# A change to a kernel

A Trainium2 kernel in raw Bass. Each change is traced through the code before it is run; then its result is given, and at the end why.

## The inputs

From the reference program:

~~~python
kernel_name = 'mk_recurrent_d2_jaxref_r8_3ac51d'
~~~

The reference program's inputs, by name, type and shape:

~~~text
L0_attn_x: float32 [8, 512, 128]
L0_attn_W: float32 [128, 384]
L0_attn_b: float32 [384]
L0_ffn_ln_g: float32 [128]
L0_ffn_ln_b: float32 [128]
L0_ffn_aw1: float32 [128, 512]
L0_ffn_ab1: float32 [512]
L0_ffn_aw2: float32 [512, 128]
L0_ffn_ab2: float32 [128]
L0_ffn_gate_w: float32 [128, 6]
L0_ffn_gate_b: float32 [6]
L0_ffn_ew1: float32 [6, 128, 256]
L0_ffn_eb1: float32 [6, 256]
L0_ffn_ew2: float32 [6, 256, 128]
L0_ffn_eb2: float32 [6, 128]
L0_ffn_gens: float32 [4, 128, 128]
L0_ffn_gc_w: float32 [256, 1]
L0_ffn_gc_b: float32 [1]
L1_attn_Mq: float32 [128, 512]
L1_attn_Mk: float32 [128, 512]
L1_attn_Mv: float32 [128, 128]
L1_ffn_Wg: float32 [128, 8]
L1_ffn_bg: float32 [8]
L1_ffn_W1: float32 [8, 128, 512]
L1_ffn_b1: float32 [8, 512]
L1_ffn_W2: float32 [8, 512, 128]
L1_ffn_b2: float32 [8, 128]
~~~

## The kernel

This version passes the check below. Parts that the changes do not touch are left out, as marked.

~~~python
from contextlib import ExitStack
import concourse.bass as bass
from concourse import mybir
F32 = mybir.dt.float32
F32R = mybir.dt.float32r
ALU = mybir.AluOpType
ACT = mybir.ActivationFunctionType
AX = mybir.AxisListType
P = 128
EPS = 1e-5
BIG = 3.0e38
TAYLOR = 12
SQUARE = 4
def recurrent_d2_kernel(nc, x, W, b, ln_g, ln_b, aw1, ab1, aw2, ab2, gate_w, gate_b, ew1, eb1, ew2, eb2,
                        gens, gc_w, gc_b, Mq, Mk, Mv, Wg, bg, W1, b1, W2, b2, out):
    B, T, D = x.shape
    TT = T // P
    NT = B * TT
    AC = aw1.shape[1] // P
    E0, H0 = ew1.shape[0], ew1.shape[2]
    EC = H0 // P
    E1, H1 = W1.shape[0], W1.shape[2]
    HC = H1 // P
    G = gens.shape[0]
    HEADS = 8
# ... lines 26 to 35 left out
    with ExitStack() as ctx:
# ... lines 37 to 43 left out
        x_all = sb("x_all", [P, NT, D])
# ... lines 45 to 51 left out
        xn_all = sb("xn_all", [P, NT, D])
        xn2T = sb("xn2T", [P, B * T])
        oh_all = sb("oh_all", [P, NT, E1])
# ... lines 55 to 57 left out
        half_neg = sb("half_neg", [P, NT])
        s_all = sbe("s_all", [P, NT, D])
# ... lines 60 to 86 left out
        bn = sbe("bn", [P, NT, 6])
        mv_st = sbe("mv_st", [P, NT, 2])
        ve = sbe("ve", [P, NT])
        rs1 = sbe("rs1", [P, NT])
        rs2 = sbe("rs2", [P, NT])
# ... lines 92 to 115 left out
        def _(sp):
# ... lines 117 to 142 left out
            for m, src in enumerate((Mq, Mk)):
# ... lines 144 to 152 left out
        def _(pool):
# ... lines 154 to 182 left out
        def _(pe):
# ... lines 184 to 195 left out
        def _(act):
# ... lines 197 to 199 left out
        def _(dve):
# ... lines 201 to 204 left out
            dve.wait_ge(bias_ok, NT)
            for t in range(NT):
# ... lines 207 to 234 left out
        def sbf(name, shape, dt=F32):
            return first.enter_context(nc.sbuf_tensor(name, shape, dt))
# ... lines 237 to 269 left out
        def _(pool):
            with pool.Fori(0, LOOPS) as i:
# ... lines 272 to 285 left out
        def phase1(eng, batch):
            with eng.Fori(0, LOOPS - 1) as i:
# ... lines 288 to 293 left out
        def _(pe):
# ... lines 295 to 335 left out
            def batch(bt, par, more, rounds):
                def after(i):
# ... lines 338 to 350 left out
                after(1)
# ... lines 352 to 382 left out
                after(3)
# ... lines 384 to 388 left out
                after(5)
                values(0)
                scores(3)
                after(7)
                turn(2)
                values(1)
                after(8)
                turn(3)
                values(2)
                after(9)
# ... lines 399 to 411 left out
        def _(act):
# ... lines 413 to 438 left out
        def _(dve):
# ... lines 440 to 476 left out
            def batch(bt, par, more, rounds):
                def after(i):
# ... lines 479 to 482 left out
                after(1)
# ... lines 484 to 509 left out
                after(3)
# ... lines 511 to 515 left out
                after(5)
                store_values(0)
                top(3)
                after(7)
                store_turned(2)
                store_values(1)
                after(8)
                store_turned(3)
                store_values(2)
                after(9)
# ... lines 526 to 534 left out
        def _(sp):
# ... lines 536 to 589 left out
        def _(pool):
# ... lines 591 to 593 left out
            for m, (hi_, lo_) in enumerate(((mq_hi, mq_lo), (mk_hi, mk_lo))):
                pool.tensor_copy(hi_[:, :, :, :], m_raw[:, m]).then_inc(m_hi, 1)
            pool.wait_ge(m_hi, 2)
            for m, (hi_, lo_) in enumerate(((mq_hi, mq_lo), (mk_hi, mk_lo))):
                pool.tensor_tensor(lo_[:, :, :, :], m_raw[:, m], hi_[:, :, :, :].bitcast(F32), ALU.subtract)\
                    .then_inc(m_lo, 1)
            with pool.Fori(0, B) as bt:
# ... lines 601 to 605 left out
        def _(pe):
# ... lines 607 to 625 left out
            def batch_products(bt, follow):
                xb = xn2T[:, bass.ds(bt * T, T)]
                def up(n):
# ... lines 629 to 631 left out
                    for i, (w, x_) in enumerate(((w_u1_hi, xb_hi), (w_u1_hi, xb_lo), (w_u1_lo, xb_hi))):
# ... lines 633 to 635 left out
                def down(n):
                    pe.wait_ge(f_h, bt * CH + n + 1 + NU)
                    if n < AC:
                        dst, w, first, last = psum[4], w_a2[:, n, :], n == 0, n == AC - 1
                        if first:
                            pe.wait_ge(f_ab, bt + 1)
                    else:
                        e, c = (n - AC) // EC, (n - AC) % EC
                        dst, w, first, last = psum[5 + e % 2], w_e2[:, n - AC, :], c == 0, c == EC - 1
                        if first:
                            pe.wait_ge(f_ea, bt * E0 + e + 1)
                    for t in range(TT):
                        mm = pe.matmul(dst[:, t * P:(t + 1) * P], hid[n % NU][:, t * P:(t + 1) * P], w,
                                       start=(first and t == 0), stop=last, skip_group_check=True)
# ... lines 650 to 680 left out
            with pe.Fori(1, B) as bt:
# ... lines 682 to 686 left out
        def _(act):
# ... lines 688 to 722 left out
            with act.Fori(1, B - 1) as bt:
# ... lines 724 to 729 left out
        def _(dve):
# ... lines 731 to 740 left out
            def chain(base):
                k = [0]
                def step(ins, last=False):
# ... lines 744 to 804 left out
                dve.wait_ge(f_lg, bt * 2 + 1)
                dve.tensor_scalar(lgT[0:E0, :], psum[7][0:E0, :], gate_bc[:, 0:1], None, ALU.add).then_inc(f_lgs, 1)
                dve.wait_ge(f_lg, bt * 2 + 2)
                step(dve.tensor_copy(lg0[:, :, :], psum[7][:, :].rearrange("p (t q) -> p t q", t=TT)[:, :, 0:E0]))
                def best(scores, m, oh):
                    step(dve.tensor_reduce(m[:, :], scores, AX.X, ALU.max))
                    step(dve.tensor_tensor(tie[:, :, :], scores, b3(m[:, :]), ALU.is_equal))
                    step(dve.tensor_tensor(tie[:, :, :], tie[:, :, :], rev[:, :, 0:E0], ALU.mult))
                    step(dve.tensor_reduce(w1t[:, :], tie[:, :, :], AX.X, ALU.max))
                    step(dve.tensor_tensor(oh[:, :, :], tie[:, :, :], b3(w1t[:, :]), ALU.is_equal))
                best(lg0[:, :, :], m1, oh1)
                step(dve.scalar_tensor_tensor(lg0[:, :, :], oh1[:, :, :], -BIG, lg0[:, :, :], ALU.mult, ALU.add))
                best(lg0[:, :, :], m2, oh2)
                dve.tensor_tensor(dm[:, :], m2[:, :], m1[:, :], ALU.subtract).then_inc(f_dm, 1)
                if follow:
                    gate_mix(bt - 1, step)
                dve.wait_ge(f_th, bt + 1)
                step(dve.tensor_scalar(w2t[:, :], th[:, :], 0.5, 0.5, ALU.mult, ALU.add))
                step(dve.tensor_scalar(w1t[:, :], th[:, :], -0.5, 0.5, ALU.mult, ALU.add))
                step(dve.tensor_tensor(oh1[:, :, :], oh1[:, :, :], b3(w1t[:, :]), ALU.mult))
                step(dve.tensor_tensor(oh2[:, :, :], oh2[:, :, :], b3(w2t[:, :]), ALU.mult))
                dve.tensor_tensor(wf[:, :, :], oh1[:, :, :], oh2[:, :, :], ALU.add).then_inc(f_w, 1)
                if follow:
                    finish(bt - 1, step)
                dve.wait_ge(f_wT, bt + 1)
                dve.tensor_copy(wT[0:E0, :], psum[7][0:E0, :]).then_inc(f_wTs, 1)
                if follow:
                    next_norm(bt - 1)
                def take_expert(e):
                    dve.wait_ge(f_dn, bt * CH + AC + (e + 1) * EC + NU)
                    if e:
                        dve.wait_ge(f_ea, bt * E0 + e + 2)
                    for t in range(TT):
                        y = psum[5 + e % 2][:, t * P:(t + 1) * P]
                        if e:
                            ins = dve.scalar_tensor_tensor(acc[:, t, :], y, wf[:, t, e:e + 1], acc[:, t, :],
                                                           ALU.mult, ALU.add)
                        else:
                            ins = dve.tensor_scalar(acc[:, t, :], y, wf[:, t, 0:1], None, ALU.mult)
                    ins.then_inc(f_ea, 1)
                take_expert(0)
                dve.wait_ge(f_dn, bt * CH + AC + NU)
                dve.tensor_tensor(abel[:, :, :], psum[4][:, :].rearrange("p (t d) -> p t d", t=TT),
                                  ab2_bc[:, :].unsqueeze(1).broadcast_to([P, TT, D]), ALU.add).then_inc(f_ab, 1)
                take_expert(1)
                dve.wait_ge(f_b, bt + 1)
                dve.wait_ge(f_ea, bt * E0 + 4)
                dve.tensor_tensor(acc[:, :, :], acc[:, :, :], psum[7][:, :].rearrange("p (t d) -> p t d", t=TT),
                                  ALU.add).then_inc(f_ba, 1)
                dve.wait_ge(f_ba, bt + 2)
                take_expert(2)
                take_expert(3)
                if follow:
                    next_scores(bt - 1)
                take_expert(4)
                if follow:
                    next_route(bt - 1, step)
                if more:
                    rest_of_x(bt + 1)
                take_expert(5)
                dve.wait_ge(f_ea, bt * E0 + E0 + 2)
                step(dve.tensor_tensor(ta[:, :, :], abel[:, :, :],
                                       gc_bc[:, 0:1, :].broadcast_to([P, TT, D]), ALU.mult))
                step(dve.tensor_tensor(tb[:, :, :], acc[:, :, :],
                                       gc_bc[:, 1:2, :].broadcast_to([P, TT, D]), ALU.mult))
                step(dve.tensor_tensor(ta[:, :, :], ta[:, :, :], tb[:, :, :], ALU.add))
                step(dve.tensor_tensor(tb[:, :, :], acc[:, :, :], abel[:, :, :], ALU.subtract))
                dve.tensor_reduce(gz[:, :], ta[:, :, :], AX.X, ALU.add).then_inc(f_gz, 1)
                return k[0]
            first = batch_steps(0, 0, False)
            per = first + FOLLOW
            with dve.Fori(1, B - 1) as bt:
                assert batch_steps(bt, bt * per + (first - per), True) == per
            batch_steps(B - 1, (B - 1) * per + (first - per), True, False)
            step, _ = chain(first + (B - 1) * per)
            gate_mix(B - 1, step)
            finish(B - 1, step)
            next_norm(B - 1)
# ... lines 883 to 890 stand in the diff
        zero = sb("zero", [P, D])
        tri = sb("tri", [P, P])
        ones = sb("ones", [P, P])
        thr = sb("thr", [P, NT])
        blk_no = sb("blk_no", [P, NB])
        cnt = sb("cnt", [P, E1])
        nblk, end, beg = (sb(n, [P, E1]) for n in ("nblk", "end", "beg"))
        slot_f = sb("slot_f", [P, NT])
        slot = sb("slot", [P, NT], mybir.dt.uint32)
        ex_f = sb("ex_f", [P, NB])
        ex = sb("ex", [P, NB], mybir.dt.int32)
        ld_b = sem("ld_b")
        t_cst = sem("t_cst")
        t_z = sem("t_z")
        t_mm = sem("t_mm")
        t_c = sem("t_c")
        t_slot = sem("t_slot")
        t_ex = sem("t_ex")
        t_sc = sem("t_sc")
        NS = 3
        ST = HEADS * TT
        SH = ST // 2
        HH = HEADS // 2
        TH = T // 2
        LO_LAG = 2
        LAG = 5
        PB = 8
        hi = [sb(f"hi{i}", [P, 2, HH, HEADS, HT], F32R) for i in range(2)]
        ql = [sb(f"ql{i}", [P, HH, HEADS, HT], F32R) for i in range(2)]
        xp_hi, xp_lo = ([sb(f"{n}{i}", [P, TH], F32R) for i in range(2)] for n in ("xp_hi", "xp_lo"))
        vt = sb("vt", [P, TT, HEADS, VD])
        vt_next = sb("vt_next", [P, TT, HEADS, VD])
        oT = sb("oT", [P, T])
        pb = [sb(f"pb{i}", [P, T]) for i in range(PB)]
        view = lambda i, a, n: pb[i][:, a * n * E1:(a + 1) * n * E1]
        run, off = (view(PB - 1, a, NT).rearrange("p (e t) -> p e t", e=E1) for a in range(2))
        gtk, reset = (view(PB - 2, a, NT).rearrange("p (e t) -> p e t", e=E1) for a in range(2))
        leb = view(PB - 3, 0, NB).rearrange("p (k e) -> p k e", e=E1)
        vs = [sb(f"vs{i}", [P, D]) for i in range(PB)]
        nmx, zz, rz = (sb(n, [P, PB]) for n in ("nmx", "zz", "rz"))
        xd = sb("xd", [P, HEADS, 2, HT])
        s1 = sb("s1", [P, NT, D])
        part = lambda a, n: xn_all[:, a:a + n, :]
        row = lambda a, n=1: part(a, n).rearrange("p a d -> p (a d)")
        xg = [row(0), row(1)]
        xgT = row(2)
        ys = [row(3), row(4)]
        hs, hT = row(5, HC), row(5 + HC, HC)
        yg, th3, ob = (part(5 + 2 * HC + i * TT, TT) for i in range(3))
        slot_b = sb("slot_b", [P, TT], mybir.dt.uint32)
        n_xd = sem("n_xd")
        n_V = sem("n_V")
        n_Vs = sem("n_Vs")
        n_vt = sem("n_vt")
        n_qk = sem("n_qk")
        n_xh = sem("n_xh")
        n_xl = sem("n_xl")
        n_hi = sem("n_hi")
        n_lo = sem("n_lo")
        n_s = sem("n_s")
        n_mx = sem("n_mx")
        n_e = sem("n_e")
        n_rz = sem("n_rz")
        n_vs = sem("n_vs")
        n_av = sem("n_av")
        n_oT = sem("n_oT")
        n_T = sem("n_T")
        n_s1 = sem("n_s1")
        m_ld = [sem(f"m_ld{i}") for i in range(2)]
        m_T = sem("m_T")
        m_Ts = sem("m_Ts")
        m_up = sem("m_up")
        m_hs = sem("m_hs")
        m_hT = sem("m_hT")
        m_h = sem("m_h")
        m_dn = sem("m_dn")
        m_y = sem("m_y")
        m_st = [sem(f"m_st{i}") for i in range(2)]
        g_sl = sem("g_sl")
        g_y = sem("g_y")
        g_th = sem("g_th")
        g_c = sem("g_c")
        g_o = sem("g_o")
        g_st = sem("g_st")
        PAIR_AT, HEADS_AT, V_AT = (0, 1, 3, 5, 7, 9, 11, 12), 7, (SH + 8, SH + 10)
        pair_of = {hb * SH + i: hb * HEADS + g for hb in range(2) for g, i in enumerate(PAIR_AT)}
        PAIRS = 2 * HEADS
        pair_bank = lambda p: psum[(3, 5)[p % 2]]
        SCORE, HEADS_T, V_NEXT = range(3)
        RING = []
        for n in range(ST):
            RING.append((SCORE, n))
            if n % SH == HEADS_AT:
                RING.append((HEADS_T, n // SH))
            if n in V_AT:
                RING.append((V_NEXT, V_AT.index(n)))
        assert len(RING) % NS == 0
        ring_bank = lambda what, num: psum[RING.index((what, num)) % NS]
        def made(what, num, first, last):
            return not (what == HEADS_T and num == 0 and first or what == V_NEXT and last)
        def ring_free(eng, bt, what, num, kind, last):
            q = RING.index((what, num)) - NS
            while q >= 0 and not made(*RING[q], kind == NONE, last):
                q -= NS
            what, num = RING[q]
            b = -1 if q < 0 else 0
            if what == SCORE:
                eng.wait_ge(n_e, bt * ST + b * ST + num + 1 + NS)
            elif what == V_NEXT:
                eng.wait_ge(n_Vs, bt * 2 + b * 2 + 2 + num + 1)
# ... lines 1001 to 1025 stand in the diff
            return bass.ds(half * TH, TH)
        SPLIT_AT = 8
        @blk.gpsimd
        def _(pool):
            pool.wait_ge(f_x1, B)
            pool.wait_ge(f_dn, B * CH + NU)
            pool.wait_ge(f_s3, B + 2)
            pool.memset(zero[:, :], 0.0).then_inc(t_z, 1)
            pool.memset(ones[:, :], 1.0).then_inc(t_cst, 1)
            pool.memset(reset[:, :, :], 1.0).then_inc(t_cst, 1)
            pool.iota(thr[:, :], pattern=[[P, NT]], base=0, channel_multiplier=0,
                      allow_small_or_imprecise_dtypes=True).then_inc(t_cst, 1)
            pool.iota(blk_no[:, :], pattern=[[1, NB]], base=0, channel_multiplier=0,
                      allow_small_or_imprecise_dtypes=True).then_inc(t_cst, 1)
            pool.wait_ge(t_cst, 4)
            pool.memset(reset[:, :, 0:1], 0.0).then_inc(t_cst, 1)
            pool.affine_select(out=tri[:, :], in_=ones[:, :], compare_op=ALU.is_gt, fill=0.0, base=0,
                               pattern=[[1, P]], channel_multiplier=-1).then_inc(t_cst, 1)
            def sum_up(k, part):
                rows = bass.ds(k * TT, TT)
                if part == 0:
                    pool.wait_ge(g_th, k * 2 + 2)
                    pool.wait_ge(g_st, k * 16 + 16)
                    pool.tensor_tensor(ob[:, :, :], th3[:, :, :], yg[:, :, :], ALU.mult).then_inc(g_c, 1)
                elif part == 1:
                    pool.wait_ge(n_s1, k * 2 + 3)
                    pool.wait_ge(g_c, k * 2 + 1)
                    pool.tensor_tensor(ob[:, :, :], ob[:, :, :], s1[:, rows, :], ALU.mult).then_inc(g_c, 1)
                else:
                    pool.wait_ge(g_c, k * 2 + 2)
                    pool.tensor_tensor(ob[:, :, :], ob[:, :, :], x_all[:, rows, :], ALU.add).then_inc(g_o, 1)
            def body(bt, kind, last):
                for n in range(ST):
                    if kind == NONE:
                        if n == 0:
                            pool.wait_ge(t_slot, 1)
                            pool.wait_ge(t_z, 1 + 16)
                        for g in (0, 1) if n == 0 else (n + 1,) if n + 1 < NT else ():
                            pool.indirect_dma_start(
                                out=x_sorted, out_offset=bass.IndirectOffsetOnAxis(ap=slot[:, g:g + 1], axis=0),
# ... lines 1066 to 1091 stand in the diff
        @blk.tensor
        def _(pe):
            pe.wait_ge(t_cst, 6)
            pe.wait_ge(f_s3, B + 2)
            pe.wait_ge(f_oh3, B)
            for i, w in enumerate((tri, ones)):
                mm = pe.matmul(psum[4][:, i * E1 * NT:(i + 1) * E1 * NT], w[:, :], oh_all[:, :, :].rearrange("p t e -> p e t"),
                               start=True, stop=True)
            mm.then_inc(t_mm, 1)
            def pair(bank, g, par):
                for i, (w_hi, w_lo) in enumerate(((mq_hi, mq_lo), (mk_hi, mk_lo))):
                    for j, (w, x_) in enumerate(((w_hi, xp_hi), (w_hi, xp_lo), (w_lo, xp_hi))):
                        mm = pe.matmul(bank[:, i * TH:(i + 1) * TH], w[:, g, :, :].rearrange("p a k -> p (a k)"),
                                       x_[par][:, :], start=(j == 0), stop=(j == 2))
                mm.then_inc(n_qk, 1)
            def v_part(bank, v):
                for j in range(HH):
                    mm = pe.matmul(bank[:, j * P:(j + 1) * P], xd[:, v * HH + j, :, :].rearrange("p a k -> p (a k)"),
                                   mv[:, :], start=True, stop=True)
                mm.then_inc(n_V, 1)
            def turn_heads(bank, t):
                pe.wait_ge(n_oT, t + 1)
                for h in range(HH):
                    mm = pe.transpose(bank[:, h * P:(h + 1) * P], oT[:, h * P:(h + 1) * P], ident[:, :])
                mm.then_inc(n_T, 1)
            def value(bt, n):
                h, m = n % ST // TT, n % TT
                pe.wait_ge(n_vs, bt * ST + n + 1 + PB)
                if n % SH == 0:
                    pe.wait_ge(n_oT, bt * 2 + n // SH + 1)
                for c in range(TT):
                    mm = pe.matmul(psum[7][c * 2 * VD:(c + 1) * 2 * VD, h % HH * P:(h % HH + 1) * P],
                                   vs[n % PB][:, c * 2 * VD:(c + 1) * 2 * VD], pb[n % PB][:, c * P:(c + 1) * P],
                                   start=(n % SH == 0), stop=(m == TT - 1), skip_group_check=True)
                mm.then_inc(n_av, 1)
            pe.wait_ge(n_xd, 1)
            pe.wait_ge(m_lo, 2)
            for v in range(2):
                v_part(pair_bank(v), v)
            pe.wait_ge(n_xl, 1)
            for g in range(HEADS):
                if g < 2:
                    pe.wait_ge(n_Vs, g + 1)
                else:
                    pe.wait_ge(n_lo, g - 1)
                pair(pair_bank(g), g, 0)
            def body(bt, kind, last):
                def score(n):
                    h, m = n // TT, n % TT
                    if n % SH == 0:
                        pe.wait_ge(n_lo, bt * PAIRS + HEADS * (n // SH + 1))
                    ring_free(pe, bt, SCORE, n, kind, last)
                    bank = ring_bank(SCORE, n)
                    par, h = h // HH, h % HH
                    keys = hi[par][:, 1, h, 2 * m:2 * m + 2, :].rearrange("p a k -> p (a k)")
                    for i, q in enumerate((hi[par][:, 0, h, :, :], ql[par][:, h, :, :])):
                        mm = pe.matmul(bank[:, :], keys, q.rearrange("p g k -> p (g k)"),
                                       start=(i == 0), stop=(i == 1))
                    mm.then_inc(n_s, 1)
                def next_pair(p):
                    if p % HEADS == 0:
                        pe.wait_ge(n_xl, bt * 2 + p // HEADS + 2)
                    pe.wait_ge(n_lo, bt * PAIRS + HEADS + p - 1)
                    pair(pair_bank(p), p % HEADS, 1 - p // HEADS)
                def next_v(v):
                    ring_free(pe, bt, V_NEXT, v, kind, last)
                    pe.wait_ge(n_xd, bt + 2)
                    v_part(ring_bank(V_NEXT, v), v)
                def heads_back(hb):
                    ring_free(pe, bt, HEADS_T, hb, kind, last)
                    turn_heads(ring_bank(HEADS_T, hb), bt * 2 + hb)
                def block(j, stage):
                    k = (bt - 1) * BB + j
                    if stage == XT:
                        n, per = uses(j)
                        pe.wait_ge(m_ld[j % 2], 16 * (n + 1) + 16 * per * (bt - 1))
                        pe.wait_ge(m_y, k + (2 if j == 0 else 1))
                        pe.transpose(psum[6][:, 0:P], xg[j % 2][:, :], ident[:, :]).then_inc(m_T, 1)
# ... lines 1170 to 1175 left out
                    elif stage == HTR:
# ... lines 1177 to 1180 left out
                    else:
                        e = pe.value_load(ex[0:1, bass.ds(k, 1)], min_val=0, max_val=E1 - 1)
                        pe.wait_ge(m_h, k + 2)
                        if j == BB - 1:
# ... lines 1185 to 1192 left out
                for n in range(ST):
                    first = n % SH == 0
                    with_value = not (kind == NONE and n < LAG)
                    if not first:
                        score(n)
                    if with_value and n % SH != LAG:
                        value(bt, n - LAG)
                    if n in pair_of and not (last and n >= SH):
# ... lines 1201 to 1203 left out
                    if n in V_AT and not last:
                        next_v(V_AT.index(n))
                    if n % SH == HEADS_AT and not (kind == NONE and n < SH):
                        heads_back(n // SH)
                    if with_value and n % SH == LAG:
                        value(bt, n - LAG)
                    for j, stage in turns.get(2 * n, []) + turns.get(2 * n + 1, []) if kind == BLOCKS else []:
                        block(j, stage)
            layer1(pe, body)
            for n in range(-LAG, 0):
                value(B, n)
            pe.wait_ge(n_s1, B * 2)
            pe.wait_ge(n_lo, B * PAIRS)
            turn_heads(pair_bank(0), B * 2)
        @blk.scalar
        def _(act):
            act.sem_inc(n_e, NS)
            act.sem_inc(n_oT, 1)
            act.sem_inc(m_y, 2)
            act.sem_inc(m_h, 1)
            act.sem_inc(m_dn, 1)
            act.wait_ge(f_x1, B)
            act.wait_ge(f_dn, B * CH + NU)
            act.wait_ge(f_s3, B + 2)
            def tokens_twice(bt):
                act.wait_ge(n_V, bt * 2)
                act.activation(xd[:, :, :, :], xn2T[:, bass.ds(bt * T, T)].rearrange("p (j k) -> p j k", j=HEADS)
                               .unsqueeze(2).broadcast_to([P, HEADS, 2, HT]), ACT.Copy).then_inc(n_xd, 1)
            def round_pair(bank, par, g, done):
                act.wait_ge(n_qk, done + 1)
                act.activation(hi[par][:, :, :, g, :], bank[:, :].rearrange("p (s h k) -> p s h k", s=2, h=HH),
                               ACT.Copy).then_inc(n_hi, 1)
            def take_values(t):
                act.wait_ge(n_av, t * SH + PB)
                act.wait_ge(n_T, t)
                act.activation(oT[:, :], psum[7][:, :], ACT.Copy).then_inc(n_oT, 1)
            act.activation(xd[:, :, :, :], xn2T[:, 0:T].rearrange("p (j k) -> p j k", j=HEADS)
                           .unsqueeze(2).broadcast_to([P, HEADS, 2, HT]), ACT.Copy).then_inc(n_xd, 1)
            def round_tokens(half, par):
                act.activation(xp_hi[par][:, :], xn2T[:, half_tokens(half)], ACT.Copy).then_inc(n_xh, 1)
            for half in range(2):
                round_tokens(half, half)
            for g in range(HEADS):
                round_pair(pair_bank(g), 0, g, g)
            def body(bt, kind, last):
                def block(j, stage):
                    k = (bt - 1) * BB + j
                    if stage == XT:
                        act.wait_ge(m_T, k + 1 + 1)
                        act.wait_ge(m_up, k + 1)
                        act.activation(xgT[:, :], psum[6][:, 0:P], ACT.Copy).then_inc(m_Ts, 1)
                    elif stage == HTR:
                        e = act.value_load(ex[0:1, bass.ds(k, 1)], min_val=0, max_val=E1 - 1)
                        act.wait_ge(m_hT, k + 1 + 1)
                        act.wait_ge(m_dn, k + 1)
                        for c in range(HC):
                            ins = act.activation(hT[:, c * P:(c + 1) * P], psum[4][:, c * P:(c + 1) * P], ACT.Relu,
                                                 bias=cols[:, bass.ds(e * HC + (ROW_B1 + c), 1)], scale=1.0)
                        ins.then_inc(m_h, 1)
                def tanh_y(k):
                    act.wait_ge(g_y, (k + 1) * 16 * TT)
                    act.wait_ge(g_o, k + 1)
                    act.activation(th3[:, :, :], yg[:, :, :], ACT.Tanh, scale=0.5).then_inc(g_th, 1)
                    act.wait_ge(g_th, k * 2 + 1)
                    act.activation(th3[:, :, :], th3[:, :, :], ACT.Copy, bias=0.5, scale=0.5).then_inc(g_th, 1)
                for n in range(ST):
                    if n % SH == LAG - 1 and not (kind == NONE and n < SH):
                        take_values(bt * 2 + n // SH)
                    act.wait_ge(n_mx, bt * ST + n + 1)
                    act.wait_ge(n_av, bt * ST + n + 1)
                    act.activation(pb[n % PB][:, :], ring_bank(SCORE, n)[:, :], ACT.Exp,
                                   bias=nmx[:, n % PB:n % PB + 1], scale=1.0,
                                   accum_out=zz[:, n % PB:n % PB + 1]).then_inc(n_e, 1)
                    if n in pair_of and not (last and n >= SH):
                        p = pair_of[n]
                        round_pair(pair_bank(p), 1 - p // HEADS, p % HEADS, bt * PAIRS + HEADS + p)
                    if n == 2:
                        act.wait_ge(n_Vs, bt * 2 + 2)
                        act.wait_ge(n_vs, bt * ST + PB)
                        act.activation(vt[:, :, :, :], vt_next[:, :, :, :], ACT.Copy).then_inc(n_vt, 1)
                    if n == SH // 2 and not last:
                        tokens_twice(bt + 1)
                    if n % SH == SPLIT_AT and not last:
                        round_tokens(bt * 2 + n // SH + 2, n // SH)
# ... lines 1288 to 1295 stand in the diff
        def _(dve):
            dve.sem_inc(n_av, PB)
            dve.sem_inc(n_s1, 1)
            dve.sem_inc(n_T, 1)
            dve.sem_inc(m_hs, 1)
            dve.sem_inc(g_o, 1)
            dve.wait_ge(f_dn, B * CH + NU)
            dve.wait_ge(f_k3, B + 1)
            dve.wait_ge(t_cst, 6)
            dve.wait_ge(f_oh3, B)
            made = [0]
            def then(ins):
                ins.then_inc(t_c, 1)
                made[0] += 1
                dve.wait_ge(t_c, made[0])
            per_e = lambda a: a.unsqueeze(2).broadcast_to([P, E1, NT])
            et = lambda a: a[:, :, :].rearrange("p e t -> p (e t)")
            dve.wait_ge(t_mm, 1)
            pre = psum[4][:, 0:E1 * NT]
            tot = psum[4][:, E1 * NT:2 * E1 * NT]
            def counts():
                then(dve.tensor_tensor_scan(et(run), et(reset), tot, 0.0, ALU.mult, ALU.add))
                then(dve.tensor_tensor(et(off), et(run), tot, ALU.subtract))
                then(dve.tensor_tensor(et(off), et(off), pre, ALU.add))
                then(dve.tensor_copy(cnt[:, :], run[:, :, NT - 1]))
                then(dve.tensor_tensor(gtk[:, :, :], per_e(cnt[:, :]),
                                       thr[:, :].unsqueeze(1).broadcast_to([P, E1, NT]), ALU.is_gt))
            def first_blocks():
                then(dve.tensor_reduce(nblk[:, :], gtk[:, :, :], AX.X, ALU.add))
                then(dve.tensor_tensor_scan(end[:, :], ones[:, 0:E1], nblk[:, :], 0.0, ALU.mult, ALU.add))
                then(dve.tensor_tensor(beg[:, :], end[:, :], nblk[:, :], ALU.subtract))
                then(dve.tensor_scalar(beg[:, :], beg[:, :], float(P), None, ALU.mult))
            def slots():
                then(dve.tensor_tensor(off[:, :, :], off[:, :, :], per_e(beg[:, :]), ALU.add))
                then(dve.tensor_tensor(off[:, :, :], off[:, :, :], oh_all[:, :, :].rearrange("p t e -> p e t"),
                                       ALU.mult))
                then(dve.tensor_reduce(slot_f[:, :], off[:, :, :].rearrange("p e t -> p t e"), AX.X, ALU.add))
                dve.tensor_copy(slot[:, :], slot_f[:, :]).then_inc(t_slot, 1)
            def block_experts():
                then(dve.tensor_tensor(leb[:, :, :], end[:, :].unsqueeze(1).broadcast_to([P, NB, E1]),
                                       blk_no[:, :].unsqueeze(2).broadcast_to([P, NB, E1]), ALU.is_le))
                then(dve.tensor_reduce(ex_f[:, :], leb[:, :, :], AX.X, ALU.add))
                then(dve.tensor_scalar(ex_f[:, :], ex_f[:, :], float(E1 - 1), None, ALU.min))
                dve.tensor_copy(ex[:, :], ex_f[:, :]).then_inc(t_ex, 1)
            def store_v(bank, v, done):
                dve.wait_ge(n_V, done + 1)
                src = bank[:, :].rearrange("p (j m r d) -> p m j r d", j=HH, m=TT, r=2)
                for r in range(2):
                    ins = dve.tensor_copy(vt_next[r * HT:(r + 1) * HT, :, v * HH:(v + 1) * HH, :],
                                          src[r * HT:(r + 1) * HT, :, :, r, :])
                ins.then_inc(n_Vs, 1)
            def rest_of_pair(bank, par, g, done):
                dve.wait_ge(n_hi, done + 1)
                parts = bank[:, :].rearrange("p (s h k) -> p s h k", s=2, h=HH)
                dve.tensor_tensor(ql[par][:, :, g, :], parts[:, 0], hi[par][:, 0, :, g, :].bitcast(F32), ALU.subtract)
                low = hi[par][KS:P, 1, :, g, :]
                dve.tensor_tensor(low, parts[KS:P, 1], low.bitcast(F32), ALU.subtract).then_inc(n_lo, 1)
            def take_heads(bank, t):
                dve.wait_ge(n_T, t + 1)
                src = bank[:, :].rearrange("p (a b c j d) -> p b a c j d", a=2, b=2, c=TT, j=2)
                for half in range(2):
                    for j in range(2):
                        ins = dve.tensor_copy(
                            s1[half * HT:(half + 1) * HT, bass.ds(t * 2 - 2, 2), :]
                            .rearrange("p a (c j d) -> p a c j d", c=TT, j=2)[:, :, :, j, :],
                            src[j * HT:(j + 1) * HT, half, :, :, j, :])
                ins.then_inc(n_s1, 1)
            def rest_of_tokens(half, par):
                dve.wait_ge(n_xh, half + 1)
                dve.tensor_tensor(xp_lo[par][:, :], xn2T[:, half_tokens(half)], xp_hi[par][:, :].bitcast(F32),
                                  ALU.subtract).then_inc(n_xl, 1)
            for half in range(2):
                rest_of_tokens(half, half)
            for v in range(2):
                store_v(pair_bank(v), v, v)
            for g in range(HEADS):
                rest_of_pair(pair_bank(g), 0, g, g)
                if g in (1, 3, 5, 7):
                    (counts, first_blocks, slots, block_experts)[g // 2]()
            dve.wait_ge(ld_b, 16)
            def inverse(bt, n):
                dve.wait_ge(n_e, bt * ST + n + 1 + NS)
                dve.wait_ge(n_vs, bt * ST + n + 1)
                dve.reciprocal(rz[:, n % PB:n % PB + 1], zz[:, n % PB:n % PB + 1]).then_inc(n_rz, 1)
            def body(bt, kind, last):
                def maxima(n):
                    dve.wait_ge(n_s, bt * ST + n + 1)
                    dve.wait_ge(n_e, bt * ST + n + 1)
                    dve.tensor_reduce(nmx[:, n % PB:n % PB + 1], ring_bank(SCORE, n)[:, :], AX.X, ALU.max,
                                      negate=True).then_inc(n_mx, 1)
                def block(j, stage):
                    k = (bt - 1) * BB + j
                    if stage == UP:
                        dve.wait_ge(m_up, k + 1 + 1)
                        dve.wait_ge(m_hT, k + 1)
                        dve.tensor_copy(hs[:, :], psum[4][:, :]).then_inc(m_hs, 1)
                    elif stage == DN:
                        e = dve.value_load(ex[0:1, bass.ds(k, 1)], min_val=0, max_val=E1 - 1)
                        n, per = uses(j)
                        dve.wait_ge(m_st[j % 2], 16 * (n + 1) + 16 * per * (bt - 1))
                        dve.wait_ge(m_dn, k + 1 + 1)
                        dve.tensor_tensor(ys[j % 2][:, :], psum[6][:, 0:D],
                                          b2_bc[:, bass.ds(e, 1), :].rearrange("p a d -> p (a d)"), ALU.add)\
                           .then_inc(m_y, 1)
                for n in range(ST):
                    maxima(n)
                    if n > 1 or not kind == NONE:
                        inverse(bt, n - 2)
                    if n - LO_LAG in pair_of and n % SH >= LO_LAG and not (last and n >= SH):
                        p = pair_of[n - LO_LAG]
                        rest_of_pair(pair_bank(p), 1 - p // HEADS, p % HEADS, bt * PAIRS + HEADS + p)
                    if n % SH == SPLIT_AT + 2 and not last:
                        rest_of_tokens(bt * 2 + n // SH + 2, n // SH)
                    if n - 1 in V_AT and not last:
                        v = V_AT.index(n - 1)
                        if v == 0:
                            dve.wait_ge(n_vt, bt + 1)
                        store_v(ring_bank(V_NEXT, v), v, bt * 2 + 2 + v)
                    if n % SH == HEADS_AT + 1 and not (kind == NONE and n < SH):
                        take_heads(ring_bank(HEADS_T, n // SH), bt * 2 + n // SH)
                    for half in range(2):
                        for j, stage in turns.get(2 * n + half, []) if kind == BLOCKS else []:
                            block(j, stage)
            layer1(dve, body)
            for n in (-2, -1):
                inverse(B, n)
            take_heads(pair_bank(0), B * 2)
        @blk.sync
        def _(sp):
            sp.sem_inc(n_vs, PB)
            sp.sem_inc(g_st, 16)
            for par in range(2):
                sp.sem_inc(m_st[par], 16)
            for s_ in (m_T, m_up, m_hT):
                sp.sem_inc(s_, 1)
            sp.wait_ge(f_x1, B)
            sp.wait_ge(f_dn, B * CH + NU)
            sp.wait_ge(f_k3, B + 1)
            sp.wait_ge(f_s3, B + 2)
            sp.dma_start(b2_bc[:, :, :], b2.rearrange("e d -> (e d)").partition_broadcast(P)).then_inc(ld_b, 16)
            sp.wait_ge(t_z, 1)
            sp.dma_start(x_sorted.rearrange("(k p) d -> p k d", p=P), zero[:, :].unsqueeze(1).broadcast_to([P, NB, D]))\
              .then_inc(t_z, 16)
            sp.wait_ge(t_sc, 16 * NT)
# ... lines 1440 to 1446 stand in the diff
                    sp.dma_start(xg[j % 2][:, :], flat(xs_v[:, bass.ds(k, 1), :])).then_inc(m_ld[j % 2], 16)
                load(0)
                load(1)
                for j in range(BB):
                    k = (bt - 1) * BB + j
                    if j + 2 < BB:
                        load(j + 2)
                    sp.wait_ge(m_y, k + 1 + 2)
                    sp.dma_start(flat(ys_v[:, bass.ds(k, 1), :]), ys[j % 2][:, :]).then_inc(m_st[j % 2], 16)
            ov = out.rearrange("b (t p) d -> p (b t) d", p=P)
            with sp.Fori(0, B) as k:
                sp.wait_ge(g_o, k + 2)
                sp.dma_start(ov[:, bass.ds(k * TT, TT), :], ob[:, :, :]).then_inc(g_st, 16)
            sp.wait_ge(g_st, 16 * B + 16)
_INS = ['L0_attn_x', 'L0_attn_W', 'L0_attn_b', 'L0_ffn_ln_g', 'L0_ffn_ln_b', 'L0_ffn_aw1', 'L0_ffn_ab1', 'L0_ffn_aw2',
        'L0_ffn_ab2', 'L0_ffn_gate_w', 'L0_ffn_gate_b', 'L0_ffn_ew1', 'L0_ffn_eb1', 'L0_ffn_ew2', 'L0_ffn_eb2',
        'L0_ffn_gens', 'L0_ffn_gc_w', 'L0_ffn_gc_b', 'L1_attn_Mq', 'L1_attn_Mk', 'L1_attn_Mv', 'L1_ffn_Wg', 'L1_ffn_bg',
        'L1_ffn_W1', 'L1_ffn_b1', 'L1_ffn_W2', 'L1_ffn_b2']
_OUTS = [((8, 512, 128), 'float32')]
def kernel(**inputs):
    import numpy as _np
    import concourse.bacc as _bacc
    from concourse import mybir as _mybir
    from concourse.bass_utils import run_bass_kernel_spmd as _run
    nc = _bacc.Bacc("TRN2", target_bir_lowering=False, num_devices=1)
    arrays, args = {}, []
    for name in _INS:
        a = _np.ascontiguousarray(inputs[name])
        arrays[f"in_{name}_dram"] = a
        args.append(nc.dram_tensor(f"in_{name}_dram", a.shape, _mybir.dt.from_np(a.dtype), kind="ExternalInput").ap())
    for i, (shape, dtype) in enumerate(_OUTS):
        dt = _mybir.dt.from_np(_np.dtype(dtype))
        args.append(nc.dram_tensor(f"out_{i}_dram", shape, dt, kind="ExternalOutput").ap())
    recurrent_d2_kernel(nc, *args)
    r = _run(nc, [arrays], core_ids=[0])
    got = tuple(r.results[0][f"out_{i}_dram"] for i in range(len(_OUTS)))
    return got[0]
~~~

## The check

Each version is built for the chip and then run in the instruction-level simulator with its race detector on. The run must end, and the outputs must be finite and agree with the reference within bounds. A version can fail by a data race, a semaphore race, a deadlock, NaN or inf, wrong values, a read of memory that it has not written, or a refusal by the build. The simulator fills memory that was never written with NaN and refuses most reads of bytes that still belong to an earlier tile. The race detector takes semaphore waits and drains, with what follows from them, as order. Queue order serves between TensorE's matmuls and transposes, except in the row-tile case below; on another engine it does not order a compute instruction's write after an earlier compute instruction's read, whatever the distance. It also counts as data races, when nothing orders them, two engines on one PSUM bank and 32-partition quadrant, reads included; two matmuls from different row tiles of one tiling mode into one bank and quadrant; and two Pool instructions in which different Q7 cores both read or both write the same 16 partitions, the cores being counted from each operand's start partition. A wait on an engine's compute instruction covers its earlier compute instructions. Most reads of SBUF or PSUM bytes last written under another tensor's name are refused, padding included.

## Change 1, to the kernel above

~~~diff
--- before.py
+++ after.py
@@ -883,8 +883,9 @@
             next_scores(B - 1)
             next_route(B - 1, step)
         early.close()
-        NB = -(-(NT + E1 - 1) // 3) * 3
-        BB = NB // 3
+        BLOCK_BATCHES = 4
+        BB = -(-(NT + E1 - 1) // BLOCK_BATCHES)
+        NB = BB * BLOCK_BATCHES
         x_sorted = nc.dram_tensor("x_sorted", [NB * P, D], F32).ap()
         y_sorted = nc.dram_tensor("y_sorted", [NB * P, D], F32).ap()
         b2_bc = sb("b2_bc", [P, E1, D])
@@ -1001,25 +1002,33 @@
             else:
                 eng.wait_ge(n_s1, bt * 2 + b * 2 + num + 1)
         NONE, BLOCKS, SUMS = range(3)
-        GATHER_AT = (3, SH + 3)
-        SUM_AT = (10, SH + 10)
+        SUM_FROM = BLOCK_BATCHES + 1
+        SUM_STARTS = (0, 10, 20)
+        SUMS_PER = len(SUM_STARTS)
+        GATHER, TANH, ADD = 2, 7, 8
+        def sum_step(bt, kind, last, n, after, length=1):
+            for i, start in enumerate(SUM_STARTS):
+                part = n - start - after
+                if kind == SUMS and 0 <= part < length and not (last and i >= B - SUMS_PER * (B - 1 - SUM_FROM)):
+                    return (bt - SUM_FROM) * SUMS_PER + i, part
+            return None, None
         TURNS = 2 * ST
-        AT = [2 + j * (TURNS - 7) // (BB - 1) for j in range(BB)]
+        AT = [4 + j * (TURNS - 11) // (BB - 1) for j in range(BB)]
         XT, UP, HTR, DN = range(4)
         turns = {}
         for j in range(BB):
-            turns.setdefault(AT[j] - 2, []).append((j, XT))
+            turns.setdefault(AT[j] - 4, []).append((j, XT))
             turns.setdefault(AT[j], []).append((j, UP))
-            turns.setdefault((AT + [TURNS - 2])[j + 1] + 1, []).append((j, DN))
-            turns.setdefault(AT[j] + 2, []).append((j, HTR))
+            turns.setdefault(AT[j] + 6, []).append((j, DN))
+            turns.setdefault(AT[j] + 3, []).append((j, HTR))
         def uses(j):
             return j // 2, (BB + 1) // 2 if j % 2 == 0 else BB // 2
         def layer1(eng, body):
             body(0, NONE, False)
             eng.wait_ge(t_ex, 1)
-            with eng.Fori(1, 4) as bt:
+            with eng.Fori(1, SUM_FROM) as bt:
                 body(bt, BLOCKS, False)
-            with eng.Fori(4, B - 1) as bt:
+            with eng.Fori(SUM_FROM, B - 1) as bt:
                 body(bt, SUMS, False)
             body(B - 1, SUMS, True)
         def half_tokens(half):
@@ -1066,26 +1075,28 @@
                                 in_=xn_all[:, g, :], in_offset=None).then_inc(t_sc, 16)
                     if n == 0:
                         pool.wait_ge(n_vt, bt + 1)
-                    if kind == SUMS and n in (1, ST // 2 + 1):
-                        pool.wait_ge(g_sl, (bt - 4) * 2 + n // (ST // 2) + 1)
+                    k, _ = sum_step(bt, kind, last, n, 1)
+                    if k is not None:
+                        pool.wait_ge(g_sl, k + 1)
                     pool.wait_ge(n_rz, bt * ST + n + 1)
                     pool.wait_ge(n_av, bt * ST + n + 1)
                     pool.tensor_tensor(vs[n % PB][:, :], vt[:, n % TT, :, :].rearrange("p j d -> p (j d)"),
                                        rz[:, n % PB:n % PB + 1].broadcast_to([P, D]), ALU.mult).then_inc(n_vs, 1)
-                    if kind == SUMS and n in (0, ST // 2):
-                        k = (bt - 4) * 2 + n // (ST // 2)
+                    k, _ = sum_step(bt, kind, last, n, 0)
+                    if k is not None:
                         if n == 0:
                             for par in range(2):
-                                pool.wait_ge(m_st[par], 16 * 3 * uses(par)[1] + 16)
+                                pool.wait_ge(m_st[par], 16 * BLOCK_BATCHES * uses(par)[1] + 16)
                         pool.wait_ge(g_o, k + 1)
                         pool.tensor_copy(slot_b[:, :], slot[:, bass.ds(k * TT, TT)]).then_inc(g_sl, 1)
-                    t = n % SH - GATHER_AT[0]
-                    if kind == SUMS and 0 <= t < TT:
+                    k, t = sum_step(bt, kind, last, n, GATHER, TT)
+                    if k is not None:
                         pool.indirect_dma_start(
                             out=yg[:, t, :], out_offset=None, in_=y_sorted,
                             in_offset=bass.IndirectOffsetOnAxis(ap=slot_b[:, t:t + 1], axis=0)).then_inc(g_y, 16)
-                    if kind == SUMS and 0 <= n % SH - SUM_AT[0] - 1 < 3 and not (last and n > SH):
-                        sum_up((bt - 4) * 2 + n // SH, n % SH - SUM_AT[0] - 1)
+                    k, part = sum_step(bt, kind, last, n, ADD, 3)
+                    if k is not None and not (last and n > SUM_STARTS[1]):
+                        sum_up(k, part)
             layer1(pool, body)
             for part in range(3):
                 sum_up(B - 1, part)
@@ -1288,8 +1299,9 @@
                     for half in range(2):
                         for j, stage in turns.get(2 * n + half, []) if kind == BLOCKS else []:
                             block(j, stage)
-                    if kind == SUMS and n in SUM_AT:
-                        tanh_y((bt - 4) * 2 + n // SH)
+                    k, _ = sum_step(bt, kind, last, n, TANH)
+                    if k is not None:
+                        tanh_y(k)
             layer1(act, body)
             take_values(B * 2)
         @blk.vector
@@ -1440,7 +1452,7 @@
             xs_v = x_sorted.rearrange("(k p) d -> p k d", p=P)
             ys_v = y_sorted.rearrange("(k p) d -> p k d", p=P)
             flat = lambda a: a.rearrange("p a d -> p (a d)")
-            with sp.Fori(1, 4) as bt:
+            with sp.Fori(1, SUM_FROM) as bt:
                 def load(j):
                     k = (bt - 1) * BB + j
                     sp.wait_ge(m_T, k + (1 if j == 0 else 0))
~~~

### Trace

1. The hunks, in order:
   - Block count: `BLOCK_BATCHES = 4`, with BB and NB reshaped. This touches the DRAM tensors x_sorted and y_sorted, ex, ex_f, blk_no and the leb view.
   - `sum_step` replaces GATHER_AT and SUM_AT, with starts 0, 10, 20 and offsets GATHER 2, TANH 7, ADD 8.
   - `AT` and `turns` are respaced. This touches psum[4], psum[6], xgT, hT, hs and the m_* semaphores.
   - `layer1` runs BLOCKS for bt 1 to SUM_FROM-1 and SUMS from there on.
   - Pool body: g_sl wait, slot_b copy behind g_o, m_st wait, gathers into yg, `sum_up`.
   - ACT: `tanh_y(k)` at `sum_step(..., TANH)`.
   - SP: `Fori(1, SUM_FROM)`.

2. Sizes. out is (8, 512, 128), so B=8, TT=4, NT=32, ST=32, SH=16. The value of E1 is in the inputs. `psum[4][:, E1*NT:2*E1*NT]` must fit 512 columns, so E1 is at most 8. With E1=8 the sum NT+E1-1 is 39, BB=10, NB=40 (39 before). leb needs 40*8=320 of 512 columns. blk_no, ex and ex_f grow by one element each. `len(RING) % NS` does not depend on BB. This closes.

3. Batches. BLOCKS covers bt=1..4, so k=(bt-1)*10+j runs 0..39 = NB-1. SP's loop is `Fori(1, 5)`, the same four trips. `uses(0)` and `uses(1)` give 5 per batch, and the wait `16 * BLOCK_BATCHES * uses(par)[1] + 16` is 336. The stores give 4*5*16=320 plus the initial 16, so 336 is reached exactly.

4. Turns for E1=8. AT is 4, 9, 15, 21, 27, 33, 39, 45, 51, 57. XT falls at 0, 5, 11, ..., 53; HTR at 7, 12, ..., 60; DN at 10, 15, ..., 63. All are below 64, so none is dropped.

5. Can PE's DN(j-1) overwrite psum[6] while ACT still copies XT(j) out of it? From j=2 on, DN(j-1) stands at turn AT[j], ahead of UP(j) in the list. DN waits `m_h, k + 2`, which is ACT's HTR(j-1). ACT's XT(j) at AT[j]-4 now precedes ACT's HTR(j-1) at AT[j]-3, and a wait on an engine's compute instruction covers its earlier compute instructions. In the other direction XT(j) waits `m_y` at k+1, so DVE has read block j-2's DN. psum[6] holds for these spacings.

6. Is psum[4] free when UP(1) at turn 9 writes it, given ACT's HTR(0) at turn 7? XT(1) no longer follows HTR(0) on ACT, so m_Ts would not cover that read. The waits of PE's UP stage are among the left-out lines. m_h starts at 1, which fits a k+1 wait, but nothing printed shows one. This remains open and carries no finding.

7. Do the block waits stall? PE XT(2) at turn 11 (n=5) needs DVE DN(0) at turn 10 (also n=5). DVE there needs score(5), which PE issued before its blocks, and DN(0) itself, which is earlier on PE. ACT HTR(0) at n=3 needs PE HTR(0) at n=3, which needs DVE UP(0) at n=2. No cycle appears here.

8. Sum indices. For bt=5, k is 0, 1, 2; for bt=6, 3, 4, 5. For the last batch, `i >= 8 - 3*2 = 2` is dropped, leaving 6 and 7. All eight k occur once. Sum 7's ADD is cut by `n > SUM_STARTS[1]` and taken by the tail `sum_up(B - 1, part)`.

9. Timetable in bt=5 for k=0 (start 0): slot_b copy at n=0, g_sl wait at n=1, gathers at n=2..5, tanh at n=7, `sum_up` parts 0, 1, 2 at n=8, 9, 10. For k=1 (start 10): slot_b copy at n=10. Both k=0's part 2 and k=1's copy fall in n=10, so their order inside that iteration matters.

10. Pool's text order at n=10. After the vs multiply comes `sum_step(bt, kind, last, n, 0)`: i=0 gives part 10, not below 1; i=1 gives part 0, so k=1. Then `pool.wait_ge(g_o, k + 1)` asks for g_o >= 2. Only further down comes `sum_step(bt, kind, last, n, ADD, 3)`, where i=0 gives 10-0-8=2, so `sum_up(0, 2)` is issued after that wait.

11. Could g_o already stand at 2? The increments of g_o printed are `dve.sem_inc(g_o, 1)` and `sum_up`'s part 2, `.then_inc(g_o, 1)`. Parts 0 and 1 increment g_c. When Pool reaches n=10 of bt=5, no part 2 has run, because bt 1..4 are BLOCKS. g_o is therefore 1, and the only instruction that would raise it stands behind the wait on the same Pool queue. The Trainium skill's overview says that each engine has its own instruction stream and program counter, and its PSUM page calls the GpSimd queue strict FIFO. The later instruction cannot pass the blocked wait.

12. Was this order harmless before? The old copies stood at n=0 and n=16, and part 2 at n%16=13. The copy for k=1 at n=16 therefore followed part 2 of k=0, and g_o was 2. The new spacing of 10 equals ADD plus part 2, so the two meet in one iteration with the wait first. The same happens at n=20 for k=2.

13. Spread of the stall. vs production ends at n=10, so PE's `value` waits on n_vs, n_av stops, and ACT and DVE follow. ACT's `tanh_y(1)` waits on g_o >= 2 as well, and SP waits on `g_o, k + 2` before the first output store. None of them increments g_o.

14. Other new accesses, briefly: yg for k=1 would be rewritten only at n=12, after part 0 at n=8 has read it. Tanh at n=7 waits for g_y at (k+1)*64, supplied by gathers at n=2..5. Neither adds a fault.

15. Forecast: the Pool wait at bt=5, n=10 depends on an increment issued behind it, on every schedule. The open point about psum[4] in step 6 is only possible and rests on left-out lines. A hang is expected.

Verdict before the run: it deadlocks (chance of passing: 3 in 100).

### Result

The version deadlocked.

~~~text
DeadlockException: Deadlock detected!
simulate(): machine quiescent with 21 timeline(s) still parked — deadlock:
  Core 0: PL waits for an instruction of its own.
  The program has branches, so an instruction said to be still to come may never run.
  Core 0: PL is stuck at I-9812 (FusedRegOps, just before kernel.py:1091): g_o (Sem219) is 1 and must be >= 2. PL I-3367 (TensorTensor, kernel.py:1065) would add 1, but comes 3 instructions after this wait, on the same engine; 4 more instructions would add to it.
  Core 0: ACT is stuck at I-7507 (EventSemaphore, just before kernel.py:1285): n_mx (Sem195) is 176 and must be >= 177. DVE I-8881 (TensorReduce, kernel.py:1396) adds 1 on each pass of its loop, and DVE is stuck in that loop at I-9101; 63 more instructions would add to it.
  Core 0: PE is stuck at I-5752 (Matmult, kernel.py:1134): n_vs (Sem198) is 179 and must be >= 180. PL I-3252 (TensorTensor, kernel.py:1083) adds 1 on each pass of its loop, and PL is stuck in that loop at I-9812; 63 more instructions would add to it.
  Core 0: DVE is stuck at I-9101 (EventSemaphore, just before kernel.py:1396): n_s (Sem194) is 176 and must be >= 177. PE I-5524 (
~~~

## Trying a fix

Steps 10 and 11 found this: the stuck PL wait before line 1091 is `pool.wait_ge(g_o, k + 1)`, needing 2 while g_o is 1; line 1065 is part 2 of `sum_up`. Issuing the ADD block before the copy supplies the count at both n=10 and n=20.

~~~diff
--- before.py
+++ after.py
@@ -1083,4 +1083,7 @@
                     pool.tensor_tensor(vs[n % PB][:, :], vt[:, n % TT, :, :].rearrange("p j d -> p (j d)"),
                                        rz[:, n % PB:n % PB + 1].broadcast_to([P, D]), ALU.mult).then_inc(n_vs, 1)
+                    k, part = sum_step(bt, kind, last, n, ADD, 3)
+                    if k is not None and not (last and n > SUM_STARTS[1]):
+                        sum_up(k, part)
                     k, _ = sum_step(bt, kind, last, n, 0)
                     if k is not None:
@@ -1095,7 +1098,4 @@
                             out=yg[:, t, :], out_offset=None, in_=y_sorted,
                             in_offset=bass.IndirectOffsetOnAxis(ap=slot_b[:, t:t + 1], axis=0)).then_inc(g_y, 16)
-                    k, part = sum_step(bt, kind, last, n, ADD, 3)
-                    if k is not None and not (last and n > SUM_STARTS[1]):
-                        sum_up(k, part)
             layer1(pool, body)
             for part in range(3):
~~~

At n=10 and n=20 part 2 now raises g_o before the copy waits for it, the last batch's n=10 included. Gathers and adds never share an iteration, so their order is unchanged. Every semaphore total stays. The remaining risk is a fault in the later batches, or the psum[4] ordering of step 6, which rests on left-out lines. A pass is likely. Chance of passing: 86 in 100.

The patched version passed the check.

The pass confirms that, with the ADD block ahead of the copy, the kernel runs to the end in the simulator with agreeing outputs; the patched version was not run on a chip. The patch cures the fault. The wait on g_o stays, and the block batches, the three sum starts and their offsets are all kept. At n=10 and n=20 the copy already depended on part 2, so no needed overlap is given up.

## Why change 1 failed

A wait blocks everything behind it in its engine's queue, so the increment that it counts must not stand later on that same engine. The rule comes from the code and the Trainium skill's PSUM page, which calls the GpSimd queue strict FIFO.

Before the change the second copy came at n=16, three iterations after part 2 at n=13. A chip would hang too, since every printed increment of g_o still to come stands behind the wait in Pool's own queue; not run there.

The trace in hindsight. The forecast was right. Steps 9 to 11 decided it, and their arithmetic holds. Step 13's `tanh_y(1)` wait on g_o was not reached: it stands at n=17, and ACT parked earlier, on n_mx at n=16. Step 6's doubt about psum[4] rested on left-out lines; the patched version keeps that spacing, and its pass shows that the simulator met no such race.

To carry over. When a schedule's spacing is shortened, compute where the previous item's last step falls against the next item's first wait on the same engine. If both land in one iteration, text order decides whether the increment precedes the wait.
